# A change to a kernel

A Trainium2 kernel in Tile for eight cores. Each change is traced through the code before it is run; then its result is given, and at the end why.

## The inputs

From the reference program:

~~~python
kernel_name = 'mk_decoder_postln_d1_seqx_r4_f4fd8a'
~~~

The reference program's inputs, by name, type and shape, before any split over the cores:

~~~text
x: bfloat16 [4, 512, 512]
fside_BxS2xS2_0: bfloat16 [4, 512, 512]
ctx_1024: bfloat16 [4, 512, 256]
L0_attn_Wqkv: bfloat16 [512, 1536]
L0_attn_bqkv: bfloat16 [1536]
L0_attn_Wo: bfloat16 [512, 512]
L0_attn_bo: bfloat16 [512]
L0_ffn_gate_w: bfloat16 [16, 512]
L0_ffn_expert_bias: bfloat16 [16]
L0_ffn_w1: bfloat16 [16, 512, 352]
L0_ffn_w2: bfloat16 [16, 352, 512]
L0_ffn_w3: bfloat16 [16, 512, 352]
L0_ffn_sw1: bfloat16 [512, 704]
L0_ffn_sw2: bfloat16 [704, 512]
L0_ffn_sw3: bfloat16 [512, 704]
~~~

## The kernel

This version passes the check below.

~~~python
import numpy as np
import concourse.bass as bass
from concourse import mybir
from concourse.masks import make_identity
BF = mybir.dt.bfloat16
F32 = mybir.dt.float32
F16 = mybir.dt.float16
OP = mybir.AluOpType
AF = mybir.ActivationFunctionType
AX = mybir.AxisListType
MAGIC = 1536.0
EPS_Q = 1e-6
GROUPS = [list(range(8))]
def input_shard_spec():
    b = ("core_a", "core_b")
    return {"x": (b, None, None), "fside_BxS2xS2_0": (b, None, None), "ctx_1024": (b, None, None)}
class K:
    def __init__(self, tc, ins, outs):
        self.tc, self.nc, self.ins, self.out = tc, tc.nc, ins, outs[0]
        self.n = 0
    def ps(self, shape, dt=F32):
        self.n += 1
        return self.psum.tile(shape, dt, tag="ps", name=f"ps{self.n}")
    def t(self, shape, dt, name, bufs=None, tag=None):
        self.n += 1
        kw = {} if bufs is None else {"bufs": bufs}
        return self.pool.tile(shape, dt, name=f"{name}_{self.n}", tag=tag or f"{name}_{self.n}", **kw)
    def copy(self, out, in_, eng):
        if eng == "v":
            self.nc.vector.tensor_copy(out, in_)
        else:
            self.nc.scalar.activation(out, in_, AF.Copy)
    def ag(self, o, i):
        tc = self.tc
        with tc.collective(replica_groups=GROUPS, shared_outs=[o], sems=1) as cc:
            (recv,) = cc.sems
            inc = cc.remote_dma_broadcast_einops(o, i, remote_sem=recv, repeat="R p f -> S p R f")
            cc.wait_inc(recv, 16, acquire=[o])
def kernel(tc, ins, outs):
    nc = tc.nc
    k = K(tc, ins, outs)
    V, S, G, T = nc.vector, nc.scalar, nc.gpsimd, nc.tensor
    out = outs[0]
    hmask = np.zeros((2, 128, 256), np.float32)
    for h in range(2):
        p = np.arange(128)[:, None]
        kk = np.arange(256)[None, :]
        hmask[h] = np.where(kk <= 2 * p + h, 0.0, -30000.0)
    import ml_dtypes
    mask_d = nc.inline_tensor(hmask.astype(ml_dtypes.bfloat16), name="cmask")
    selm = np.zeros((4, 128, 8), np.float32)
    for b in range(4):
        selm[b, :, 2 * b : 2 * b + 2] = 1.0
    sel_d = nc.inline_tensor(selm, name="cselm")
    exq = np.zeros((16, 28, 128), np.float32)
    slot_of = {}
    ns = 0
    chunk_slot = []
    for c in range(44):
        es = sorted({(128 * c + p) // 352 for p in range(128)})
        key = (es[0], (128 * c) % 352 if len(es) > 1 else -1)
        if key not in slot_of:
            slot_of[key] = ns
            for p in range(128):
                exq[(128 * c + p) // 352, ns, p] = 1.0
            ns += 1
        chunk_slot.append(slot_of[key])
    NS = ns
    exp_d = nc.inline_tensor(exq[:, :NS].astype(ml_dtypes.bfloat16), name="cexp")
    pid = nc.sync.partition_id()
    par = pid % 2
    bat = pid // 2
    with tc.sbuf_pool(name="sb", bufs=1) as pool, tc.psum_pool(name="psum", bufs=8) as psum:
        k.pool, k.psum = pool, psum
        t, ps = k.t, k.ps
        xk = t([128, 4, 512], BF, "xk", tag="T4a")
        xo = t([128, 2, 512], BF, "xo")
        nc.sync.dma_start(out=xk[:], in_=ins["x"][0].rearrange("(j p) d -> p j d", p=128))
        nc.sync.dma_start(
            out=xo[:],
            in_=ins["x"].rearrange("b (t p two) d -> (b two) p t d", two=2, p=128)[bass.ds(par, 1)].rearrange("o p t d -> p (o t) d"),
        )
        wqkv = t([128, 4, 1536], BF, "wqkv", tag="T16")
        wq_v = ins["L0_attn_Wqkv"][:].rearrange("(c p) n -> p c n", p=128)
        for c in range(4):
            nc.sync.dma_start(out=wqkv[:, c, :], in_=wq_v[:, c, :])
        b12 = t([12, 128], BF, "b12")
        nc.scalar.dma_start(out=b12[:], in_=ins["L0_attn_bqkv"][:].rearrange("(c p) -> c p", p=128))
        bv = t([1, 512], BF, "bv")
        nc.scalar.dma_start(out=bv[:], in_=ins["L0_attn_bqkv"][1024:1536].rearrange("(o n) -> o n", o=1))
        bo = t([1, 512], BF, "bo")
        nc.scalar.dma_start(out=bo[:], in_=ins["L0_attn_bo"][:].rearrange("(o n) -> o n", o=1))
        maskq = t([128, 256], BF, "maskq")
        nc.sync.dma_start(out=maskq[:], in_=mask_d[bass.ds(par, 1)].rearrange("o p n -> p (o n)"))
        wo = t([128, 4, 512], BF, "wo", tag="T4d")
        nc.sync.dma_start(out=wo[:], in_=ins["L0_attn_Wo"][:].rearrange("(c p) n -> p c n", p=128))
        w1q = t([128, 4, 512], BF, "w1q", tag="w1q")
        nc.sync.dma_start(out=w1q[:], in_=ins["fside_BxS2xS2_0"][0].rearrange("(c p) n -> p c n", p=128))
        w2q = t([128, 4, 256], BF, "w2q")
        nc.sync.dma_start(out=w2q[:], in_=ins["ctx_1024"][0].rearrange("(c p) n -> p c n", p=128))
        selt = t([128, 8], F32, "selt")
        nc.sync.dma_start(out=selt[:], in_=sel_d[bass.ds(bat, 1)].rearrange("o p n -> p (o n)"))
        gw = t([16, 512], BF, "gw")
        nc.scalar.dma_start(out=gw[:], in_=ins["L0_ffn_gate_w"][:])
        eb = t([1, 16], BF, "eb")
        nc.scalar.dma_start(out=eb[:], in_=ins["L0_ffn_expert_bias"][:].rearrange("(o n) -> o n", o=1))
        SW1 = t([128, 4, 704], BF, "SW1")
        SW3 = t([128, 4, 704], BF, "SW3")
        SW2 = t([128, 6, 512], BF, "SW2")
        nc.sync.dma_start(out=SW1[:], in_=ins["L0_ffn_sw1"][:].rearrange("(c p) n -> p c n", p=128))
        nc.sync.dma_start(out=SW3[:], in_=ins["L0_ffn_sw3"][:].rearrange("(c p) n -> p c n", p=128))
        nc.sync.dma_start(out=SW2[:, 0:5, :], in_=ins["L0_ffn_sw2"][0:640, :].rearrange("(c p) n -> p c n", p=128))
        nc.sync.dma_start(out=SW2[0:64, 5, :], in_=ins["L0_ffn_sw2"][640:704, :])
        W1, W3, W2 = [], [], []
        w2v = ins["L0_ffn_w2"][:].rearrange("e i d -> (e i) d").rearrange("(c p) d -> p c d", p=128)
        for g in range(4):
            W1.append(t([128, 4, 1408], BF, "W1", bufs=3, tag="W1"))
            W3.append(t([128, 4, 1408], BF, "W3", bufs=3, tag="W3"))
            W2.append(t([128, 11, 512], BF, "W2", bufs=3, tag="W2"))
            for e in range(4):
                nc.sync.dma_start(out=W1[g][:, :, 352 * e : 352 * (e + 1)], in_=ins["L0_ffn_w1"][4 * g + e].rearrange("(c p) i -> p c i", p=128))
                nc.sync.dma_start(out=W3[g][:, :, 352 * e : 352 * (e + 1)], in_=ins["L0_ffn_w3"][4 * g + e].rearrange("(c p) i -> p c i", p=128))
            nc.sync.dma_start(out=W2[g][:, 0:6, :], in_=w2v[:, 11 * g : 11 * g + 6, :])
            nc.sync.dma_start(out=W2[g][:, 6:11, :], in_=w2v[:, 11 * g + 6 : 11 * g + 11, :])
        idb = t([128, 128], BF, "idb")
        make_identity(nc, idb[:])
        idf = t([128, 128], F32, "idf")
        make_identity(nc, idf[:])
        idh = t([128, 128], F16, "idh")
        make_identity(nc, idh[:])
        onesr = t([1, 128], BF, "onesr")
        V.memset(onesr[:], 1.0)
        onesf = t([128, 128], F32, "onesf")
        V.memset(onesf[:], 1.0)
        mhalf = t([128, 4], F32, "mhalf")
        V.memset(mhalf[:], -0.5)
        phalf = t([128, 4], F32, "phalf")
        V.memset(phalf[:], 0.5)
        magic = t([128, 1], F32, "magic")
        V.memset(magic[:], MAGIC)
        bT = t([128, 12], F32, "bT")
        p_ = ps([128, 12], BF)
        T.transpose(p_[:], b12[:], idb[0:12, 0:12])
        V.tensor_copy(bT[:], p_[:])
        xT = t([128, 4, 512], BF, "xT", tag="T4b")
        xoT = t([128, 4, 256], BF, "xoT", tag="hq1")
        for c in range(4):
            p_ = ps([128, 4, 128], BF)
            for j in range(4):
                T.transpose(p_[:, j, :], xk[:, j, 128 * c : 128 * c + 128], idb[:])
            k.copy(xT[:, c, :], p_[:].rearrange("p j n -> p (j n)"), "v" if c % 2 else "s")
        for c2 in range(2):
            p_ = ps([128, 2, 2, 128], BF)
            for ci in range(2):
                c = 2 * c2 + ci
                for j in range(2):
                    T.transpose(p_[:, ci, j, :], xo[:, j, 128 * c : 128 * c + 128], idb[:])
            k.copy(xoT[:, 2 * c2 : 2 * c2 + 2, :], p_[:].rearrange("p c j n -> p c (j n)"), "v" if c2 else "s")
        qT = t([128, 4, 256], BF, "qT", tag="hq0")
        kT = t([128, 4, 512], BF, "kT", tag="T4c")
        va = t([128, 4, 16, 33], BF, "va", tag="T7")
        V.memset(va[:, :, :, 32:33], 1.0)
        sc_q = 1.0 / float(np.sqrt(32.0))
        for c in range(4):
            p_ = ps([128, 256])
            for d in range(4):
                T.matmul(p_[:], lhsT=wqkv[:, d, 128 * c : 128 * c + 128], rhs=xoT[:, d, :], start=d == 0, stop=d == 3)
            V.tensor_scalar(qT[:, c, :], p_[:], bT[:, c : c + 1], sc_q, OP.add, OP.mult)
            p_ = ps([128, 512])
            for d in range(4):
                T.matmul(p_[:], lhsT=wqkv[:, d, 512 + 128 * c : 512 + 128 * c + 128], rhs=xT[:, d, :], start=d == 0, stop=d == 3)
            S.activation(kT[:, c, :], p_[:], AF.Identity, bias=bT[:, 4 + c : 5 + c])
        for j in range(4):
            p_ = ps([128, 512])
            for d in range(4):
                T.matmul(p_[:], lhsT=xT[:, d, 128 * j : 128 * j + 128], rhs=wqkv[:, d, 1024:1536], start=d == 0, stop=False)
            T.matmul(p_[:], lhsT=onesr[:], rhs=bv[:], start=False, stop=True)
            V.tensor_copy(va[:, j, :, 0:32], p_[:].rearrange("p (h n) -> p h n", h=16))
        ao = t([128, 2, 16, 32], BF, "ao", tag="ao")
        for tt in range(2):
            nk = 256 * (tt + 1)
            nj = nk // 128
            for h in range(16):
                c, r = h // 4, 32 * (h % 4)
                s_ = ps([128, nk])
                T.matmul(s_[:, nk - 256 :], lhsT=idb[:], rhs=maskq[:], start=True, stop=False, skip_group_check=True)
                T.matmul(s_[:], lhsT=qT[r : r + 32, c, 128 * tt : 128 * tt + 128], rhs=kT[r : r + 32, c, 0:nk], start=False, stop=True, skip_group_check=True)
                nm = t([128, 1], F32, "nm", bufs=4, tag="nm")
                V.tensor_reduce(nm[:], s_[:], AX.X, OP.max, negate=True)
                pe = t([128, 512], BF, "pe", bufs=3, tag="pe")
                S.activation(pe[:, 0:nk], s_[:], AF.Exp, bias=nm[:])
                pt_ = ps([128, 4, 128], BF)
                for j in range(nj):
                    T.transpose(pt_[:, j, :], pe[:, 128 * j : 128 * j + 128], idb[:])
                pt = t([128, 4, 128], BF, "pt", bufs=3, tag="pt")
                k.copy(pt[:, 0:nj, :], pt_[:, 0:nj, :], "v" if h % 2 else "s")
                o_ = ps([128, 33])
                for j in range(nj):
                    T.matmul(o_[:], lhsT=pt[:, j, :], rhs=va[:, j, h, :], start=j == 0, stop=j == nj - 1)
                rs = t([128, 1], F32, "rs", bufs=4, tag="rs")
                V.reciprocal(rs[:], o_[:, 32:33])
                V.tensor_scalar(ao[:, tt, h, :], o_[:, 0:32], rs[:], None, OP.mult)
        def layernorm(src_tiles, dst):
            st = t([128, 2, 6], F32, "st")
            mv = t([128, 2, 2], F32, "mv")
            rstd = t([128, 2], F32, "rstd")
            for i in range(2):
                V.bn_stats(st[:, i, :], src_tiles[i])
                V.bn_aggr(mv[:, i, :], st[:, i, :])
            ve = t([128, 2], F32, "ve")
            V.tensor_scalar(ve[:], mv[:, :, 1], 1e-5, None, OP.add)
            G.tensor_tensor(rstd[:], ve[:], mhalf[:, 0:2], OP.pow)
            for i in range(2):
                V.tensor_scalar(dst[:, i, :], src_tiles[i], mv[:, i, 0:1], rstd[:, i : i + 1], OP.subtract, OP.mult)
        aoT = t([128, 4, 256], BF, "aoT", tag="aoT")
        for c2 in range(2):
            p_ = ps([128, 2, 2, 128], BF)
            for ci in range(2):
                for j in range(2):
                    T.transpose(p_[:, ci, j, :], ao[:, j].rearrange("p h n -> p (h n)")[:, 128 * (2 * c2 + ci) : 128 * (2 * c2 + ci) + 128], idb[:])
            k.copy(aoT[:, 2 * c2 : 2 * c2 + 2, :], p_[:].rearrange("p c j n -> p c (j n)"), "v" if c2 else "s")
        x1p = t([128, 2, 512], F32, "x1p", tag="T4a")
        for tt in range(2):
            p_ = ps([128, 512])
            for c in range(4):
                T.matmul(p_[:], lhsT=aoT[:, c, 128 * tt : 128 * tt + 128], rhs=wo[:, c, :], start=c == 0, stop=False)
            T.matmul(p_[:], lhsT=onesr[:], rhs=bo[:], start=False, stop=True)
            V.tensor_tensor(x1p[:, tt, :], p_[:], xo[:, tt, :], OP.add)
        x1 = t([128, 2, 512], F32, "x1")
        layernorm([x1p[:, 0, :], x1p[:, 1, :]], x1)
        def amax_cols(src, n, nd, dt, ident, cols, tagn):
            per = 512 // (128 * n) if dt == F32 else 1024 // (128 * n)
            nch = nd // 128
            for c0 in range(0, nch, per):
                m = min(per, nch - c0)
                p_ = ps([128, m, n, 128], dt)
                for c in range(m):
                    for i in range(n):
                        T.transpose(p_[:, c, i, :], src[i][:, 128 * (c0 + c) : 128 * (c0 + c) + 128], ident[:])
                V.tensor_reduce(cols[:, c0 : c0 + m], p_[:].rearrange("p c i n -> p c (i n)"), AX.X, OP.max, apply_absolute_value=True)
        def w_inv_amax(wq, nd, tagn):
            nc4 = nd // 128
            a = t([128, nc4], F32, f"wam{tagn}")
            amax_cols([wq[:, i, :] for i in range(4)], 4, nd, BF, idb, a[:], f"w{tagn}")
            r = t([128, nc4], F32, f"wri{tagn}")
            V.tensor_scalar(r[:], a[:], EPS_Q, None, OP.max)
            V.reciprocal(r[:], r[:])
            return r
        rw1 = w_inv_amax(w1q, 512, "a")
        rw2 = w_inv_amax(w2q, 256, "b")
        def bcast_row(col, n, tagn):
            p_ = ps([128, n, 128])
            for c in range(n):
                dg = t([128, 128], F32, "dg", bufs=3, tag="dg")
                V.tensor_scalar(dg[:], idf[:], col[:, c : c + 1], None, OP.mult)
                T.matmul(p_[:, c, :], lhsT=onesf[:], rhs=dg[:], start=True, stop=True)
            return p_[:].rearrange("p a b -> p (a b)")
        def smooth_quant(xs_in, wq, rw, nd, tagn):
            nch = nd // 128
            send = t([128, nch], F32, f"send{tagn}")
            amax_cols(xs_in, 2, nd, F32, idf, send[:], f"x{tagn}")
            allm = t([128, 8, nch], F32, f"allm{tagn}")
            k.ag(allm[:], send[:])
            am = t([128, nch, 8], F32, f"amm{tagn}")
            V.tensor_tensor(am[:], allm[:].rearrange("p r c -> p c r"), selt[:].unsqueeze(1).to_broadcast([128, nch, 8]), OP.mult)
            ax = t([128, nch], F32, f"ax{tagn}")
            V.tensor_reduce(ax[:], am[:], AX.X, OP.max)
            raw = t([128, nch], F32, f"raw{tagn}")
            V.scalar_tensor_tensor(raw[:], ax[:], EPS_Q, rw[:], OP.max, OP.mult)
            sv = t([128, nch], F32, f"sv{tagn}")
            G.tensor_tensor(sv[:], raw[:], phalf[:, 0:nch], OP.pow)
            V.tensor_scalar(sv[:], sv[:], EPS_Q, None, OP.max)
            rv = t([128, nch], F32, f"rv{tagn}")
            V.reciprocal(rv[:], sv[:])
            s_row = bcast_row(sv, nch, f"s{tagn}")
            r_row = bcast_row(rv, nch, f"r{tagn}")
            scales = t([128, 6], F32, f"scl{tagn}")
            def quant(src, row, idx):
                y = t([128, nd], F32, "y", bufs=2, tag="y")
                V.tensor_tensor(y[:], src, row, OP.mult)
                mx = t([128, 1], F32, f"mx{tagn}", bufs=3, tag=f"mx{tagn}")
                V.tensor_reduce(mx[:], y[:], AX.X, OP.max, apply_absolute_value=True)
                V.tensor_scalar(scales[:, idx : idx + 1], mx[:], EPS_Q, 1.0 / 127.0, OP.max, OP.mult)
                inv = t([128, 1], F32, f"inv{tagn}", bufs=3, tag=f"inv{tagn}")
                V.reciprocal(inv[:], scales[:, idx : idx + 1])
                q = t([128, nd], F16, "q", bufs=2, tag="q")
                S.activation(q[:], y[:], AF.Identity, bias=magic[:], scale=inv[:])
                return q
            xqT = t([128, nch, 2, 128], BF, f"xqT{tagn}", tag="xqT")
            wqT = t([128, nch, 4, 128], BF, f"wqT{tagn}", tag="wqT")
            def flip(q, dstT, i, eng):
                p_ = ps([128, nch, 128], F16)
                for c in range(nch):
                    T.transpose(p_[:, c, :], q[:, 128 * c : 128 * c + 128], idh[:])
                if eng == "v":
                    V.tensor_scalar(dstT[:, :, i, :], p_[:], -MAGIC, None, OP.add)
                else:
                    S.activation(dstT[:, :, i, :], p_[:], AF.Copy, bias=-MAGIC)
            for i in range(4):
                flip(quant(wq[:, i, :], s_row, 2 + i), wqT, i, "s")
            for i in range(2):
                flip(quant(xs_in[i], r_row, i), xqT, i, "s")
            wrow = bcast_row(scales[:, 2:6], 4, f"w{tagn}")
            wr = t([128, 512], F32, "wr", tag="wr")
            S.activation(wr[:], wrow, AF.Copy)
            hs = []
            for i in range(2):
                p_ = ps([128, 512])
                for c in range(nch):
                    T.matmul(p_[:], lhsT=xqT[:, c, i, :], rhs=wqT[:, c].rearrange("p a b -> p (a b)"), start=c == 0, stop=c == nch - 1)
                h_ = t([128, 512], F32, f"hq{i}", tag=f"hq{i}")
                V.scalar_tensor_tensor(h_[:], p_[:], scales[:, i : i + 1], wr[:], OP.mult, OP.mult)
                hs.append(h_)
            return hs
        h1 = smooth_quant([x1[:, 0, :], x1[:, 1, :]], w1q, rw1, 512, "1")
        a = t([128, 2, 256], F32, "a", tag="aoT")
        for i in range(2):
            sg = t([128, 256], F32, "sg", bufs=2, tag="y")
            S.activation(sg[:], h1[i][:, 0:256], AF.Silu)
            V.tensor_tensor(a[:, i, :], sg[:], h1[i][:, 256:512], OP.mult)
        h2 = smooth_quant([a[:, 0, :], a[:, 1, :]], w2q, rw2, 256, "2")
        x2p = t([128, 2, 512], F32, "x2p", tag="T4b")
        for i in range(2):
            V.tensor_tensor(x2p[:, i, :], h2[i][:], x1[:, i, :], OP.add)
        x2 = t([128, 2, 512], F32, "x2", tag="T4d")
        layernorm([x2p[:, 0, :], x2p[:, 1, :]], x2)
        gwT = t([128, 4, 16], F32, "gwT")
        p_ = ps([128, 4, 16], BF)
        for c in range(4):
            T.transpose(p_[:, c, :], gw[:, 128 * c : 128 * c + 128], idb[0:16, 0:16])
        V.tensor_copy(gwT[:], p_[:])
        ebr = t([128, 16], F32, "ebr")
        p_ = ps([128, 16])
        T.matmul(p_[:], lhsT=onesr[:], rhs=eb[:], start=True, stop=True)
        V.tensor_copy(ebr[:], p_[:])
        x2Tf = t([128, 4, 256], F32, "x2Tf", tag="T4c")
        x2T = t([128, 4, 256], BF, "x2T", tag="w1q")
        for c2 in range(2):
            p_ = ps([128, 2, 2, 128])
            for ci in range(2):
                c = 2 * c2 + ci
                for j in range(2):
                    T.transpose(p_[:, ci, j, :], x2[:, j, 128 * c : 128 * c + 128], idf[:])
            S.activation(x2T[:, 2 * c2 : 2 * c2 + 2, :], p_[:].rearrange("p c j n -> p c (j n)"), AF.Copy)
            V.tensor_copy(x2Tf[:, 2 * c2 : 2 * c2 + 2, :], p_[:].rearrange("p c j n -> p c (j n)"))
        lg = ps([128, 2, 16])
        for j in range(2):
            for c in range(4):
                T.matmul(lg[:, j, :], lhsT=x2Tf[:, c, 128 * j : 128 * j + 128], rhs=gwT[:, c, :], start=c == 0, stop=c == 3)
        sc = t([128, 2, 16], F32, "sc")
        S.activation(sc[:], lg[:], AF.Sigmoid)
        scb = t([128, 2, 16], F32, "scb")
        V.tensor_tensor(scb[:], sc[:], ebr[:].unsqueeze(1).to_broadcast([128, 2, 16]), OP.add)
        gm = t([128, 2, 8], F32, "gm")
        V.memset(gm[:], -1e30)
        V.tensor_reduce(gm[:, :, 0:4], scb[:].rearrange("p t (g e) -> p t g e", g=4), AX.X, OP.max)
        top = t([128, 2, 8], F32, "top")
        gsel = t([128, 2, 4], F32, "gsel")
        msk = t([128, 2, 16], F32, "msk")
        sel = t([128, 2, 16], F32, "sel")
        top4 = t([128, 2, 8], F32, "top4")
        for j in range(2):
            V.max(top[:, j, :], gm[:, j, :])
            V.tensor_scalar(gsel[:, j, :], gm[:, j, 0:4], top[:, j, 1:2], 1.0, OP.is_ge, OP.subtract)
        V.scalar_tensor_tensor(
            msk[:].rearrange("p t (g e) -> p (t g) e", g=4),
            gsel[:].rearrange("p t g -> p (t g)").unsqueeze(2).to_broadcast([128, 8, 4]),
            1e30,
            scb[:].rearrange("p t (g e) -> p (t g) e", g=4),
            OP.mult,
            OP.add,
        )
        wsum = t([128, 2], F32, "wsum")
        cw = t([128, 2, 16], F32, "cw")
        for j in range(2):
            V.max(top4[:, j, :], msk[:, j, :])
            V.scalar_tensor_tensor(sel[:, j, :], msk[:, j, :], top4[:, j, 3:4], sc[:, j, :], OP.is_ge, OP.mult)
        V.tensor_reduce(wsum[:], sel[:], AX.X, OP.add)
        V.reciprocal(wsum[:], wsum[:])
        V.tensor_tensor(cw[:], sel[:], wsum[:].unsqueeze(2).to_broadcast([128, 2, 16]), OP.mult)
        cwT = t([16, 256], BF, "cwT")
        p_ = ps([16, 2, 128])
        for j in range(2):
            T.transpose(p_[:, j, :], cw[:, j, :], idf[:])
        V.tensor_copy(cwT[:], p_[:].rearrange("p j n -> p (j n)"))
        exm = t([16, NS, 128], BF, "exm", tag="T7")
        nc.gpsimd.dma_start(out=exm[:], in_=exp_d[:])
        cwB = t([128, NS, 256], BF, "cwB", tag="T16")
        yps = [psum.tile([128, 512], F32, tag="yacc", name=f"yacc{i}", bufs=2) for i in range(2)] if False else [ps([128, 512]) for _ in range(2)]
        def up(w1, w3, lo, n, cwslot):
            p_ = ps([128, 2, 256])
            for m, w in ((0, w1), (1, w3)):
                for d in range(4):
                    T.matmul(p_[0:n, m, :], lhsT=w[:, d, lo : lo + n], rhs=x2T[:, d, :], start=d == 0, stop=d == 3)
            sg = t([128, 256], BF, "sgc", bufs=3, tag="dg")
            S.activation(sg[0:n], p_[0:n, 0, :], AF.Silu)
            h_ = t([128, 256], BF, "hc", bufs=3, tag="pe")
            V.tensor_tensor(h_[0:n], p_[0:n, 1, :], sg[0:n], OP.mult)
            if cwslot is None:
                return h_
            h2_ = t([128, 256], BF, "hw", bufs=3, tag="pt")
            V.tensor_tensor(h2_[:], h_[:], cwB[:, cwslot, :], OP.mult)
            return h2_
        def down(h_, n, w, first, last):
            for j in range(2):
                T.matmul(yps[j][:], lhsT=h_[0:n, 128 * j : 128 * j + 128], rhs=w, start=first, stop=last)
        def bc(s):
            n = min(2, NS - s)
            p_ = ps([128, 2, 256])
            for i in range(n):
                T.matmul(p_[:, i, :], lhsT=exm[:, s + i, :], rhs=cwT[:], start=True, stop=True)
            S.activation(cwB[:, s : s + n, :], p_[:, 0:n, :], AF.Copy)
        work = [("s", c) for c in range(6)] + [("e", c) for c in range(44)]
        prev = None
        for idx, (kind, c) in enumerate(work):
            if kind == "s":
                n = 128 if c < 5 else 64
                cur = (up(SW1, SW3, 128 * c, n, None), n, SW2[0:n, c, :])
            else:
                if c == 0:
                    for s in range(0, NS, 2):
                        bc(s)
                cur = (up(W1[c // 11], W3[c // 11], 128 * (c % 11), 128, chunk_slot[c]), 128, W2[c // 11][:, c % 11, :])
            if prev is not None:
                down(*prev, idx == 1, False)
            prev = cur
        down(*prev, False, True)
        yo = t([128, 2, 512], F32, "yo", tag="T4a")
        for j in range(2):
            V.tensor_tensor(yo[:, j, :], yps[j][:], x2[:, j, :], OP.add)
        xf = t([128, 2, 512], BF, "xf", tag="ao")
        layernorm([yo[:, 0, :], yo[:, 1, :]], xf)
        ya = t([128, 8, 1024], BF, "ya", tag="T16")
        k.ag(ya[:], xf[:].rearrange("p t d -> p (t d)"))
        ov = out.rearrange("b (t p two) d -> b two p t d", two=2, p=128)
        for r in range(8):
            [nc.sync, nc.scalar][r % 2].dma_start(out=ov[r // 2][r % 2], in_=ya[:, r, :].rearrange("p (t d) -> p t d", t=2))
~~~

## The check

Each version is built for the chip and then run in the instruction-level simulator with its race detector on. The run must end, and the outputs must be finite and agree with the reference within bounds. A version can fail by a data race, a semaphore race, a deadlock, NaN or inf, wrong values, a read of memory that it has not written, or a refusal by the build. The simulator fills memory that was never written with NaN and refuses most reads of bytes that still belong to an earlier tile. Tile gives a tile its slot at its first write; tiles of one tag take their slots in the order in which the code first writes them, while other ready work may be reordered; a deadlock over slots is found when the kernel is built.

## Change 1, to the kernel above

~~~diff
--- before.py
+++ after.py
@@ -18,9 +18,10 @@
     def __init__(self, tc, ins, outs):
         self.tc, self.nc, self.ins, self.out = tc, tc.nc, ins, outs[0]
         self.n = 0
-    def ps(self, shape, dt=F32):
+    def ps(self, shape, dt=F32, tag="ps", bufs=None):
         self.n += 1
-        return self.psum.tile(shape, dt, tag="ps", name=f"ps{self.n}")
+        kw = {} if bufs is None else {"bufs": bufs}
+        return self.psum.tile(shape, dt, tag=tag, name=f"ps{self.n}", **kw)
     def t(self, shape, dt, name, bufs=None, tag=None):
         self.n += 1
         kw = {} if bufs is None else {"bufs": bufs}
@@ -41,13 +42,17 @@
     k = K(tc, ins, outs)
     V, S, G, T = nc.vector, nc.scalar, nc.gpsimd, nc.tensor
     out = outs[0]
-    hmask = np.zeros((2, 128, 256), np.float32)
+    import ml_dtypes
+    pp = np.arange(128)[:, None]
+    ii = np.arange(128)[None, :]
+    hm01 = np.zeros((2, 128, 2, 128), np.float32)
+    hmneg = np.zeros((2, 128, 2, 128), np.float32)
     for h in range(2):
-        p = np.arange(128)[:, None]
-        kk = np.arange(256)[None, :]
-        hmask[h] = np.where(kk <= 2 * p + h, 0.0, -30000.0)
-    import ml_dtypes
-    mask_d = nc.inline_tensor(hmask.astype(ml_dtypes.bfloat16), name="cmask")
+        own, oth = pp <= ii, pp <= ii + h - 1
+        hm01[h] = np.stack([own, oth], 1)
+        hmneg[h] = np.where(np.stack([own.T, oth.T], 1), 0.0, -30000.0)
+    hm = np.stack([hm01, hmneg], 1).astype(ml_dtypes.bfloat16)
+    mask_d = nc.inline_tensor(hm, name="cmask")
     selm = np.zeros((4, 128, 8), np.float32)
     for b in range(4):
         selm[b, :, 2 * b : 2 * b + 2] = 1.0
@@ -70,28 +75,29 @@
     pid = nc.sync.partition_id()
     par = pid % 2
     bat = pid // 2
-    with tc.sbuf_pool(name="sb", bufs=1) as pool, tc.psum_pool(name="psum", bufs=8) as psum:
-        k.pool, k.psum = pool, psum
+    with tc.sbuf_pool(name="sb", bufs=1) as pool:
+        k.pool = pool
+        psA = tc.psum_pool(name="psA", bufs=2)
+        k.psum = psA.__enter__()
+        ps2 = lambda shape, dt=F32: k.ps(shape, dt, "s2", 3)
         t, ps = k.t, k.ps
-        xk = t([128, 4, 512], BF, "xk", tag="T4a")
-        xo = t([128, 2, 512], BF, "xo")
-        nc.sync.dma_start(out=xk[:], in_=ins["x"][0].rearrange("(j p) d -> p j d", p=128))
-        nc.sync.dma_start(
-            out=xo[:],
-            in_=ins["x"].rearrange("b (t p two) d -> (b two) p t d", two=2, p=128)[bass.ds(par, 1)].rearrange("o p t d -> p (o t) d"),
-        )
+        xk = t([128, 4, 512], BF, "xk", tag="xk")
+        xv = ins["x"].rearrange("b (t p two) d -> (b two) p t d", two=2, p=128)
+        nc.sync.dma_start(out=xk[:, 0:2, :], in_=xv[bass.ds(par, 1)].rearrange("o p t d -> p (o t) d"))
+        nc.sync.dma_start(out=xk[:, 2:4, :], in_=xv[bass.ds(1 - par, 1)].rearrange("o p t d -> p (o t) d"))
+        xo = xk[:, 0:2, :]
         wqkv = t([128, 4, 1536], BF, "wqkv", tag="T16")
         wq_v = ins["L0_attn_Wqkv"][:].rearrange("(c p) n -> p c n", p=128)
-        for c in range(4):
-            nc.sync.dma_start(out=wqkv[:, c, :], in_=wq_v[:, c, :])
+        for c in range(3):
+            nc.sync.dma_start(out=wqkv[:, :, 512 * c : 512 * c + 512], in_=wq_v[:, :, 512 * c : 512 * c + 512])
         b12 = t([12, 128], BF, "b12")
         nc.scalar.dma_start(out=b12[:], in_=ins["L0_attn_bqkv"][:].rearrange("(c p) -> c p", p=128))
         bv = t([1, 512], BF, "bv")
         nc.scalar.dma_start(out=bv[:], in_=ins["L0_attn_bqkv"][1024:1536].rearrange("(o n) -> o n", o=1))
         bo = t([1, 512], BF, "bo")
         nc.scalar.dma_start(out=bo[:], in_=ins["L0_attn_bo"][:].rearrange("(o n) -> o n", o=1))
-        maskq = t([128, 256], BF, "maskq")
-        nc.sync.dma_start(out=maskq[:], in_=mask_d[bass.ds(par, 1)].rearrange("o p n -> p (o n)"))
+        mask = t([128, 2, 2, 128], BF, "mask")
+        nc.sync.dma_start(out=mask[:], in_=mask_d[bass.ds(par, 1)].rearrange("o m p a n -> p (o m) a n"))
         wo = t([128, 4, 512], BF, "wo", tag="T4d")
         nc.sync.dma_start(out=wo[:], in_=ins["L0_attn_Wo"][:].rearrange("(c p) n -> p c n", p=128))
         w1q = t([128, 4, 512], BF, "w1q", tag="w1q")
@@ -116,7 +122,7 @@
         for g in range(4):
             W1.append(t([128, 4, 1408], BF, "W1", bufs=3, tag="W1"))
             W3.append(t([128, 4, 1408], BF, "W3", bufs=3, tag="W3"))
-            W2.append(t([128, 11, 512], BF, "W2", bufs=3, tag="W2"))
+            W2.append(t([128, 11, 512], BF, "W2", bufs=2, tag="W2"))
             for e in range(4):
                 nc.sync.dma_start(out=W1[g][:, :, 352 * e : 352 * (e + 1)], in_=ins["L0_ffn_w1"][4 * g + e].rearrange("(c p) i -> p c i", p=128))
                 nc.sync.dma_start(out=W3[g][:, :, 352 * e : 352 * (e + 1)], in_=ins["L0_ffn_w3"][4 * g + e].rearrange("(c p) i -> p c i", p=128))
@@ -143,63 +149,137 @@
         T.transpose(p_[:], b12[:], idb[0:12, 0:12])
         V.tensor_copy(bT[:], p_[:])
         xT = t([128, 4, 512], BF, "xT", tag="T4b")
-        xoT = t([128, 4, 256], BF, "xoT", tag="hq1")
-        for c in range(4):
-            p_ = ps([128, 4, 128], BF)
-            for j in range(4):
-                T.transpose(p_[:, j, :], xk[:, j, 128 * c : 128 * c + 128], idb[:])
-            k.copy(xT[:, c, :], p_[:].rearrange("p j n -> p (j n)"), "v" if c % 2 else "s")
-        for c2 in range(2):
-            p_ = ps([128, 2, 2, 128], BF)
-            for ci in range(2):
-                c = 2 * c2 + ci
-                for j in range(2):
-                    T.transpose(p_[:, ci, j, :], xo[:, j, 128 * c : 128 * c + 128], idb[:])
-            k.copy(xoT[:, 2 * c2 : 2 * c2 + 2, :], p_[:].rearrange("p c j n -> p c (j n)"), "v" if c2 else "s")
+        for jj in range(2):
+            for c2 in range(2):
+                p_ = ps([128, 2, 2, 128], BF)
+                for ci in range(2):
+                    for j in range(2):
+                        c = 2 * c2 + ci
+                        T.transpose(p_[:, ci, j, :], xk[:, 2 * jj + j, 128 * c : 128 * c + 128], idb[:])
+                k.copy(xT[:, 2 * c2 : 2 * c2 + 2, 256 * jj : 256 * jj + 256], p_[:].rearrange("p c j n -> p c (j n)"), "v" if c2 else "s")
         qT = t([128, 4, 256], BF, "qT", tag="hq0")
         kT = t([128, 4, 512], BF, "kT", tag="T4c")
         va = t([128, 4, 16, 33], BF, "va", tag="T7")
         V.memset(va[:, :, :, 32:33], 1.0)
         sc_q = 1.0 / float(np.sqrt(32.0))
-        for c in range(4):
-            p_ = ps([128, 256])
+        def qk_proj(c):
+            p_ = ps2([128, 2, 512])
             for d in range(4):
-                T.matmul(p_[:], lhsT=wqkv[:, d, 128 * c : 128 * c + 128], rhs=xoT[:, d, :], start=d == 0, stop=d == 3)
-            V.tensor_scalar(qT[:, c, :], p_[:], bT[:, c : c + 1], sc_q, OP.add, OP.mult)
-            p_ = ps([128, 512])
+                T.matmul(p_[:, 0, 0:256], lhsT=wqkv[:, d, 128 * c : 128 * c + 128], rhs=xT[:, d, 0:256], start=d == 0, stop=d == 3)
+            V.tensor_scalar(qT[:, c, :], p_[:, 0, 0:256], bT[:, c : c + 1], sc_q, OP.add, OP.mult)
             for d in range(4):
-                T.matmul(p_[:], lhsT=wqkv[:, d, 512 + 128 * c : 512 + 128 * c + 128], rhs=xT[:, d, :], start=d == 0, stop=d == 3)
-            S.activation(kT[:, c, :], p_[:], AF.Identity, bias=bT[:, 4 + c : 5 + c])
-        for j in range(4):
+                T.matmul(p_[:, 1, :], lhsT=wqkv[:, d, 512 + 128 * c : 512 + 128 * c + 128], rhs=xT[:, d, :], start=d == 0, stop=d == 3)
+            if c % 2:
+                V.tensor_scalar(kT[:, c, :], p_[:, 1, :], bT[:, 4 + c : 5 + c], None, OP.add)
+            else:
+                S.activation(kT[:, c, :], p_[:, 1, :], AF.Identity, bias=bT[:, 4 + c : 5 + c])
+        def v_proj(j):
             p_ = ps([128, 512])
             for d in range(4):
                 T.matmul(p_[:], lhsT=xT[:, d, 128 * j : 128 * j + 128], rhs=wqkv[:, d, 1024:1536], start=d == 0, stop=False)
             T.matmul(p_[:], lhsT=onesr[:], rhs=bv[:], start=False, stop=True)
             V.tensor_copy(va[:, j, :, 0:32], p_[:].rearrange("p (h n) -> p h n", h=16))
         ao = t([128, 2, 16, 32], BF, "ao", tag="ao")
-        for tt in range(2):
-            nk = 256 * (tt + 1)
-            nj = nk // 128
-            for h in range(16):
-                c, r = h // 4, 32 * (h % 4)
-                s_ = ps([128, nk])
-                T.matmul(s_[:, nk - 256 :], lhsT=idb[:], rhs=maskq[:], start=True, stop=False, skip_group_check=True)
-                T.matmul(s_[:], lhsT=qT[r : r + 32, c, 128 * tt : 128 * tt + 128], rhs=kT[r : r + 32, c, 0:nk], start=False, stop=True, skip_group_check=True)
-                nm = t([128, 1], F32, "nm", bufs=4, tag="nm")
-                V.tensor_reduce(nm[:], s_[:], AX.X, OP.max, negate=True)
-                pe = t([128, 512], BF, "pe", bufs=3, tag="pe")
-                S.activation(pe[:, 0:nk], s_[:], AF.Exp, bias=nm[:])
-                pt_ = ps([128, 4, 128], BF)
-                for j in range(nj):
-                    T.transpose(pt_[:, j, :], pe[:, 128 * j : 128 * j + 128], idb[:])
-                pt = t([128, 4, 128], BF, "pt", bufs=3, tag="pt")
-                k.copy(pt[:, 0:nj, :], pt_[:, 0:nj, :], "v" if h % 2 else "s")
-                o_ = ps([128, 33])
-                for j in range(nj):
-                    T.matmul(o_[:], lhsT=pt[:, j, :], rhs=va[:, j, h, :], start=j == 0, stop=j == nj - 1)
-                rs = t([128, 1], F32, "rs", bufs=4, tag="rs")
-                V.reciprocal(rs[:], o_[:, 32:33])
-                V.tensor_scalar(ao[:, tt, h, :], o_[:, 0:32], rs[:], None, OP.mult)
+        rl = t([128, 2, 16], F32, "rl")
+        m01 = mask[:, 0]
+        pts = {}
+        def scores(c, cc):
+            for rp in range(2):
+                s_ = ps2([128, 2, 512])
+                for ri in range(2):
+                    r = 32 * (2 * rp + ri)
+                    for a in range(2):
+                        T.matmul(s_[:, ri, 256 * a : 256 * a + 256], lhsT=kT[r : r + 32, c, 256 * a : 256 * a + 128], rhs=qT[r : r + 32, c, :], start=True, stop=True)
+                pt = t([128, 2, 2, 2, 128], BF, "pt1", bufs=4, tag="pt1")
+                S.activation(pt[:].rearrange("p r a b n -> p r (a b n)"), s_[:], AF.Exp)
+                V.tensor_tensor(pt[:, :, :, 0, :], pt[:, :, :, 0, :], m01.unsqueeze(1).to_broadcast([128, 2, 2, 128]), OP.mult)
+                pts[(c, rp)] = pt
+        def late(cp):
+            for rp in range(2):
+                s_ = ps2([128, 2, 2, 2, 128])
+                for ri in range(2):
+                    r = 32 * (2 * rp + ri)
+                    for ci in range(2):
+                        for a in range(2):
+                            c = 2 * cp + ci
+                            T.matmul(s_[:, ri, ci, a, :], lhsT=kT[r : r + 32, c, 256 * a + 128 : 256 * a + 256], rhs=qT[r : r + 32, c, 128:256], start=True, stop=True)
+                pt = t([128, 2, 2, 2, 128], BF, "pt2", bufs=3, tag="pt2")
+                S.activation(pt[:].rearrange("p r c a n -> p (r c a n)"), s_[:].rearrange("p r c a n -> p (r c a n)"), AF.Exp)
+                v = pt[:].rearrange("p r c a n -> p (r c) a n")
+                V.tensor_tensor(v, v, m01.unsqueeze(1).to_broadcast([128, 4, 2, 128]), OP.mult)
+                pts[("l", cp, rp)] = pt
+        def av(cp):
+            for tt in range(2):
+                o_ = ps([128, 8, 33])
+                for hh in range(8):
+                    ci, rr = hh // 4, hh % 4
+                    h = 8 * cp + hh
+                    p1, p2 = pts[(2 * cp + ci, rr // 2)], pts[("l", cp, rr // 2)]
+                    blocks = [(p1[:, rr % 2, a, tt, :], va[:, 2 * a, h, :]) for a in range(2)]
+                    if tt:
+                        blocks += [(p2[:, rr % 2, ci, a, :], va[:, 2 * a + 1, h, :]) for a in range(2)]
+                    for i, (l_, r_) in enumerate(blocks):
+                        T.matmul(o_[:, hh, :], lhsT=l_, rhs=r_, start=i == 0, stop=i == len(blocks) - 1)
+                rv_ = rl[:, tt, 8 * cp : 8 * cp + 8]
+                V.reciprocal(rv_, o_[:, :, 32])
+                V.tensor_tensor(ao[:, tt, 8 * cp : 8 * cp + 8, :], o_[:, :, 0:32], rv_.unsqueeze(2).to_broadcast([128, 8, 32]), OP.mult)
+        qk_proj(0)
+        scores(0, 0)
+        qk_proj(1)
+        scores(1, 0)
+        late(0)
+        qk_proj(2)
+        for j in range(4):
+            v_proj(j)
+        scores(2, 1)
+        av(0)
+        qk_proj(3)
+        scores(3, 1)
+        late(1)
+        av(1)
+        ok = t([128, 32], F32, "ok")
+        okc = t([128, 1], F32, "okc")
+        rlf = rl[:].rearrange("p a h -> p (a h)")
+        V.tensor_scalar(ok[:], rlf, 1e20, None, OP.is_lt)
+        V.scalar_tensor_tensor(ok[:], rlf, 1e-30, ok[:], OP.is_gt, OP.mult)
+        V.tensor_reduce(okc[:], ok[:], AX.X, OP.add)
+        def attention_true_max():
+            for tt in range(2):
+                nj = 2 * (tt + 1)
+                for h in range(16):
+                    c, r = h // 4, 32 * (h % 4)
+                    s_ = ps([128, nj, 128])
+                    n = 0
+                    for jb in range(tt + 1):
+                        for a in range(2):
+                            T.matmul(s_[:, n, :], lhsT=qT[r : r + 32, c, 128 * tt : 128 * tt + 128], rhs=kT[r : r + 32, c, 256 * a + 128 * jb : 256 * a + 128 * jb + 128], start=True, stop=True)
+                            n += 1
+                    sm = t([128, 4, 128], F32, "sm", bufs=4, tag="pt1")
+                    if tt:
+                        V.tensor_copy(sm[:, 0:2, :], s_[:, 0:2, :])
+                    V.tensor_tensor(sm[:, nj - 2 : nj, :], s_[:, nj - 2 : nj, :], mask[:, 1], OP.add)
+                    nm = t([128, 1], F32, "nm", bufs=2, tag="nm")
+                    V.tensor_reduce(nm[:], sm[:, 0:nj, :], AX.XY, OP.max, negate=True)
+                    pe = t([128, 4, 128], BF, "pe", bufs=4, tag="pt1")
+                    S.activation(pe[:, 0:nj, :], sm[:, 0:nj, :], AF.Exp, bias=nm[:])
+                    pt_ = ps([128, 4, 128], BF)
+                    for j in range(nj):
+                        T.transpose(pt_[:, j, :], pe[:, j, :], idb[:])
+                    pt = t([128, 4, 128], BF, "ptf", bufs=3, tag="pt2")
+                    V.tensor_copy(pt[:, 0:nj, :], pt_[:, 0:nj, :])
+                    o_ = ps([128, 33])
+                    for j in range(nj):
+                        T.matmul(o_[:], lhsT=pt[:, j, :], rhs=va[:, 2 * (j % 2) + j // 2, h, :], start=j == 0, stop=j == nj - 1)
+                    rs = t([128, 1], F32, "rs", bufs=2, tag="rs")
+                    V.reciprocal(rs[:], o_[:, 32:33])
+                    V.tensor_scalar(ao[:, tt, h, :], o_[:, 0:32], rs[:], None, OP.mult)
+        psA.__exit__(None, None, None)
+        psB = tc.psum_pool(name="psB", bufs=8)
+        k.psum = psB.__enter__()
+        okp = ps([1, 1])
+        T.matmul(okp[:], lhsT=okc[:], rhs=onesf[:, 0:1], start=True, stop=True)
+        flag = t([1, 1], mybir.dt.int32, "flag")
+        V.tensor_scalar(flag[:], okp[:], 4095.5, None, OP.is_lt)
         def layernorm(src_tiles, dst):
             st = t([128, 2, 6], F32, "st")
             mv = t([128, 2, 2], F32, "mv")
@@ -213,21 +293,9 @@
             for i in range(2):
                 V.tensor_scalar(dst[:, i, :], src_tiles[i], mv[:, i, 0:1], rstd[:, i : i + 1], OP.subtract, OP.mult)
         aoT = t([128, 4, 256], BF, "aoT", tag="aoT")
-        for c2 in range(2):
-            p_ = ps([128, 2, 2, 128], BF)
-            for ci in range(2):
-                for j in range(2):
-                    T.transpose(p_[:, ci, j, :], ao[:, j].rearrange("p h n -> p (h n)")[:, 128 * (2 * c2 + ci) : 128 * (2 * c2 + ci) + 128], idb[:])
-            k.copy(aoT[:, 2 * c2 : 2 * c2 + 2, :], p_[:].rearrange("p c j n -> p c (j n)"), "v" if c2 else "s")
         x1p = t([128, 2, 512], F32, "x1p", tag="T4a")
-        for tt in range(2):
-            p_ = ps([128, 512])
-            for c in range(4):
-                T.matmul(p_[:], lhsT=aoT[:, c, 128 * tt : 128 * tt + 128], rhs=wo[:, c, :], start=c == 0, stop=False)
-            T.matmul(p_[:], lhsT=onesr[:], rhs=bo[:], start=False, stop=True)
-            V.tensor_tensor(x1p[:, tt, :], p_[:], xo[:, tt, :], OP.add)
         x1 = t([128, 2, 512], F32, "x1")
-        layernorm([x1p[:, 0, :], x1p[:, 1, :]], x1)
+        send1 = t([128, 4], F32, "send1")
         def amax_cols(src, n, nd, dt, ident, cols, tagn):
             per = 512 // (128 * n) if dt == F32 else 1024 // (128 * n)
             nch = nd // 128
@@ -246,8 +314,28 @@
             V.tensor_scalar(r[:], a[:], EPS_Q, None, OP.max)
             V.reciprocal(r[:], r[:])
             return r
+        def post_attn():
+            for c2 in range(2):
+                p_ = ps([128, 2, 2, 128], BF)
+                for ci in range(2):
+                    for j in range(2):
+                        T.transpose(p_[:, ci, j, :], ao[:, j].rearrange("p h n -> p (h n)")[:, 128 * (2 * c2 + ci) : 128 * (2 * c2 + ci) + 128], idb[:])
+                k.copy(aoT[:, 2 * c2 : 2 * c2 + 2, :], p_[:].rearrange("p c j n -> p c (j n)"), "v" if c2 else "s")
+            for tt in range(2):
+                p_ = ps([128, 512])
+                for c in range(4):
+                    T.matmul(p_[:], lhsT=aoT[:, c, 128 * tt : 128 * tt + 128], rhs=wo[:, c, :], start=c == 0, stop=False)
+                T.matmul(p_[:], lhsT=onesr[:], rhs=bo[:], start=False, stop=True)
+                V.tensor_tensor(x1p[:, tt, :], p_[:], xo[:, tt, :], OP.add)
+            layernorm([x1p[:, 0, :], x1p[:, 1, :]], x1)
+            amax_cols([x1[:, 0, :], x1[:, 1, :]], 2, 512, F32, idf, send1[:], "x1")
         rw1 = w_inv_amax(w1q, 512, "a")
         rw2 = w_inv_amax(w2q, 256, "b")
+        post_attn()
+        bad = nc.values_load(flag[0:1, 0:1], engines=[mybir.EngineType.PE, mybir.EngineType.DVE, mybir.EngineType.Activation, mybir.EngineType.Pool, mybir.EngineType.SP], min_val=0, max_val=1)
+        with tc.If(bad > 0):
+            attention_true_max()
+            post_attn()
         def bcast_row(col, n, tagn):
             p_ = ps([128, n, 128])
             for c in range(n):
@@ -255,10 +343,11 @@
                 V.tensor_scalar(dg[:], idf[:], col[:, c : c + 1], None, OP.mult)
                 T.matmul(p_[:, c, :], lhsT=onesf[:], rhs=dg[:], start=True, stop=True)
             return p_[:].rearrange("p a b -> p (a b)")
-        def smooth_quant(xs_in, wq, rw, nd, tagn):
+        def smooth_quant(xs_in, wq, rw, nd, tagn, send=None):
             nch = nd // 128
-            send = t([128, nch], F32, f"send{tagn}")
-            amax_cols(xs_in, 2, nd, F32, idf, send[:], f"x{tagn}")
+            if send is None:
+                send = t([128, nch], F32, f"send{tagn}")
+                amax_cols(xs_in, 2, nd, F32, idf, send[:], f"x{tagn}")
             allm = t([128, 8, nch], F32, f"allm{tagn}")
             k.ag(allm[:], send[:])
             am = t([128, nch, 8], F32, f"amm{tagn}")
@@ -287,7 +376,7 @@
                 S.activation(q[:], y[:], AF.Identity, bias=magic[:], scale=inv[:])
                 return q
             xqT = t([128, nch, 2, 128], BF, f"xqT{tagn}", tag="xqT")
-            wqT = t([128, nch, 4, 128], BF, f"wqT{tagn}", tag="wqT")
+            wqT = t([128, nch, 4, 128], BF, f"wqT{tagn}", tag="xk")
             def flip(q, dstT, i, eng):
                 p_ = ps([128, nch, 128], F16)
                 for c in range(nch):
@@ -312,7 +401,7 @@
                 V.scalar_tensor_tensor(h_[:], p_[:], scales[:, i : i + 1], wr[:], OP.mult, OP.mult)
                 hs.append(h_)
             return hs
-        h1 = smooth_quant([x1[:, 0, :], x1[:, 1, :]], w1q, rw1, 512, "1")
+        h1 = smooth_quant([x1[:, 0, :], x1[:, 1, :]], w1q, rw1, 512, "1", send1)
         a = t([128, 2, 256], F32, "a", tag="aoT")
         for i in range(2):
             sg = t([128, 256], F32, "sg", bufs=2, tag="y")
@@ -386,7 +475,7 @@
         exm = t([16, NS, 128], BF, "exm", tag="T7")
         nc.gpsimd.dma_start(out=exm[:], in_=exp_d[:])
         cwB = t([128, NS, 256], BF, "cwB", tag="T16")
-        yps = [psum.tile([128, 512], F32, tag="yacc", name=f"yacc{i}", bufs=2) for i in range(2)] if False else [ps([128, 512]) for _ in range(2)]
+        yps = [ps([128, 512]) for _ in range(2)]
         def up(w1, w3, lo, n, cwslot):
             p_ = ps([128, 2, 256])
             for m, w in ((0, w1), (1, w3)):
@@ -435,3 +524,4 @@
         ov = out.rearrange("b (t p two) d -> b two p t d", two=2, p=128)
         for r in range(8):
             [nc.sync, nc.scalar][r % 2].dma_start(out=ov[r // 2][r % 2], in_=ya[:, r, :].rearrange("p (t d) -> p t d", t=2))
+        psB.__exit__(None, None, None)
~~~

### Trace

1. Hunks in order.
   - `ps` gains `tag` and `bufs`.
   - `cmask` becomes a 2x2x128x2x128 table of 0/1 and 0/-30000.
   - The PSUM pool splits into `psA` (tag "ps" x2, tag "s2" x3), then `psB` (x8).
   - `xk` holds own-parity and other-parity tokens, and `xo` is a slice of it. `wqkv` loads by column blocks. `maskq` becomes `mask`.
   - `W2` drops from 3 slots to 2.
   - `xT` is rebuilt, `xoT` goes, and q/k/v become functions.
   - Attention becomes key-major with no max subtraction (tags "pt1" x4, "pt2" x3). A check builds `flag`.
   - `attention_true_max` and `post_attn` rerun under `tc.If(bad > 0)`.
   - `send1` is passed into `smooth_quant`. `wqT` moves to tag "xk". `yps` is simplified, and `psB` is closed at the end.

2. Mask table. `np.stack([own, oth], 1)` is (128,2,128), and stacking both tables at axis 1 gives (h, m, p, a, n). The DMA view "o m p a n -> p (o m) a n" is [128,2,2,128], the shape of `mask`.
   Token number is 256t+2p+two. Own key p against query i needs p<=i. For the other parity, h=0 needs 2p+1<=2i, so p<=i-1; h=1 needs 2p<=2i+1, so p<=i. `pp <= ii + h - 1` gives both. The negative table uses `.T`, which is query-major as the fallback needs.

3. Token layout. `xk[:, 0:2]` is parity `par` with t=0,1, and `xk[:, 2:4]` is parity `1 - par`. `xT` column 256*jj+128*j+n is therefore (own/other, t, n), and the q columns 0:256 are own tokens. `va` index j follows: 0 own t0, 1 own t1, 2 other t0, 3 other t1. `1 - par` is a register expression with the constant on the left; no printed line shows it accepted, so a small doubt stays.

4. PSUM space. "s2" tiles are [128,2,512] F32, 4096 B, two banks, times 3 = 6 banks. "ps" x2 adds 2, so exactly 8. `o_` is 8*33*4 = 1056 B, within one bank. `psA.__exit__` comes before `psB` takes its 8 banks, and `k.ps` reads `self.psum` at call time, so `attention_true_max`, called later, uses `psB`.

5. Do matmuls from different row tiles meet in one bank? In `scores`, r = 32*(2*rp+ri), and `ri` picks the 512-column bank. Both `a` writes in a bank share r. In `late`, ri again picks the bank, and the four (ci,a) writes share r. Different row tiles therefore hit different banks inside a tile, and the Trainium skill's PSUM page names a clash only for the same bank.

6. Accumulation flags. Each score matmul is a one-shot start/stop, so clearing the bank's bits harms nothing. In `av`, head hh runs its 2 or 4 matmuls to stop before hh+1 starts. The start of hh+1 clears bits only, on a finished group, and columns are disjoint (33 each). In `qk_proj` the q group is in bank 0 and the k group in bank 1.

7. Contents of `av`. Head h=8cp+hh: c=2cp+ci, rr=h%4, rp=rr//2, ri=rr%2. `p1[:, rr%2, a, tt, :]` pairs with `va[:, 2*a, h]`, the t0 keys. For tt=1, `p2[:, rr%2, ci, a]` pairs with `va[:, 2*a+1, h]`, the t1 keys. First trip h=0, tt=0: two blocks, both masked by `pt[:, :, :, 0, :]`. Last h=15, tt=1: p1 from (3,1) unmasked, and p2 from ("l",1,1) masked. The sums match causal attention.

8. Slots of "pt1". scores(0) and scores(1) fill all 4. `scores(2, 1)` is written before `av(0)`, so its first pt needs a slot that only `av(0)` frees. Does this cycle? `av(0)` needs pt1 tiles 1-4, pt2 tiles 1-2, `va` and a "ps" slot. None depends on scores(2), whose pending `s_` tiles take only "s2" slots. It may be scheduled past the blocked Exp, so the fifth slot opens. `late(1)` wants pt2 tiles 3 and 4; three slots hold one and `av(0)` frees the rest. No cycle.

9. Operand legality. The mask multiply has three free dims, SBUF on both sides, bf16, in place with an identical pattern. The Exp reads two adjacent banks in one instruction, which the Trainium skill's advanced-details page allows. `V.reciprocal(rv_, o_[:, :, 32])` has one PSUM input. The multiply into `ao` has one PSUM and one SBUF input. GpSimd gets no PSUM operand.

10. The flag. `rl` is written for tt 0,1 and cp 0,1, so all 32 columns exist. `ok` is 1 in range; `okc` is 32 per partition, and the matmul gives 4096. `is_lt 4095.5` yields 0 when all is well. An Exp overflow would leave inf*0 = NaN on the way. The drawn inputs are not printed; that depends on scores near 88, far above a normal decoder's scale.

11. The branch. `post_attn` runs unconditionally first, so `aoT`, `x1p`, `x1`, `send1` are written either way. The fallback reads `qT`, `kT`, `va`, `mask`, `xo`. Their tags are reused by `h_`, `x2Tf`, `exm` and `wqT`, all first written after the If. `sm` is F32 [128,4,128] = 2048 B, the pt1 size; `pe` fits too. With tt=0, nj=2 and `sm[:, 0:2]` is written by the add; with tt=1 the copy fills 0:2 and the add 2:4.

12. Could the If block weight DMAs? `W1[3]` is written before the If, but its slot frees only in the expert loop after it. An If is one scheduling unit, so a blocked DMA outside may be placed after it. Were it a full code-order boundary this would deadlock; nothing printed says so. `W2[2]` waits for `W2[0]`, last read in `down` of c=10, and is needed at c=22, so two slots suffice.

13. Space in bytes.
   - Weights: W1 33792, W3 33792, W2 22528, SW 17408.
   - T16 16384 (`ya`), T7 7168 (NS=28), pt1 8192, pt2 6144.
   - Eight 4096 buffers (xk, T4a-d, w1q, x1, y) 32768.
   - Six 2048 (hq0, hq1, ao, aoT, xqT, wr) 12288, plus w2q 2048 and q 2048.
   - pe, pt, dg 4608; rows and gw 4352 with `mask`; identities and ones 1792; other small tiles about 4350.
   - The sum is about 209,660 against 212,992. The old layout had the third W2 slot, `xo`, a separate `wqT` and wider pe/pt, and was larger.

14. Weighing. No certain fault was found. The riskiest new access is `wqT` writing over `xk`, which the residual reads twice; the second reader, `post_attn` inside the If, is written before `smooth_quant`, and Tile's release of `xk` depends on all its accessors. The remaining doubts are the If beside slot-blocked DMAs, and the builder's handling of `1 - par` and `values_load`. The forecast is a pass.

Verdict before the run: it passes the check (chance of passing: 77 in 100).

### Result

The version passed the check.

## Why change 1 passed

A near version was refused by the build:

~~~text
ValueError: Not enough space for pool "sb" with 223.71875 kb per partition, max_allocated=0 in MemoryType.SB. There was 207.8740234375 kb per partition left
Pool allocated at kernel.py:93
~~~

From that version to this one:

~~~diff
--- before.py
+++ after.py
@@ -123,5 +123,5 @@
             W1.append(t([128, 4, 1408], BF, "W1", bufs=3, tag="W1"))
             W3.append(t([128, 4, 1408], BF, "W3", bufs=3, tag="W3"))
-            W2.append(t([128, 11, 512], BF, "W2", bufs=3, tag="W2"))
+            W2.append(t([128, 11, 512], BF, "W2", bufs=2, tag="W2"))
             for e in range(4):
                 nc.sync.dma_start(out=W1[g][:, :, 352 * e : 352 * (e + 1)], in_=ins["L0_ffn_w1"][4 * g + e].rearrange("(c p) i -> p c i", p=128))
@@ -255,5 +255,5 @@
                             T.matmul(s_[:, n, :], lhsT=qT[r : r + 32, c, 128 * tt : 128 * tt + 128], rhs=kT[r : r + 32, c, 256 * a + 128 * jb : 256 * a + 128 * jb + 128], start=True, stop=True)
                             n += 1
-                    sm = t([128, 4, 128], F32, "sm", bufs=1, tag="sm")
+                    sm = t([128, 4, 128], F32, "sm", bufs=4, tag="pt1")
                     if tt:
                         V.tensor_copy(sm[:, 0:2, :], s_[:, 0:2, :])
@@ -261,10 +261,10 @@
                     nm = t([128, 1], F32, "nm", bufs=2, tag="nm")
                     V.tensor_reduce(nm[:], sm[:, 0:nj, :], AX.XY, OP.max, negate=True)
-                    pe = t([128, 4, 128], BF, "pe", bufs=1, tag="pe1")
+                    pe = t([128, 4, 128], BF, "pe", bufs=4, tag="pt1")
                     S.activation(pe[:, 0:nj, :], sm[:, 0:nj, :], AF.Exp, bias=nm[:])
                     pt_ = ps([128, 4, 128], BF)
                     for j in range(nj):
                         T.transpose(pt_[:, j, :], pe[:, j, :], idb[:])
-                    pt = t([128, 4, 128], BF, "ptf", bufs=1, tag="pt1f")
+                    pt = t([128, 4, 128], BF, "ptf", bufs=3, tag="pt2")
                     V.tensor_copy(pt[:, 0:nj, :], pt_[:, 0:nj, :])
                     o_ = ps([128, 33])
@@ -377,5 +377,5 @@
                 return q
             xqT = t([128, nch, 2, 128], BF, f"xqT{tagn}", tag="xqT")
-            wqT = t([128, nch, 4, 128], BF, f"wqT{tagn}", tag="wqT")
+            wqT = t([128, nch, 4, 128], BF, f"wqT{tagn}", tag="xk")
             def flip(q, dstT, i, eng):
                 p_ = ps([128, nch, 128], F16)
~~~

The place closest to breaking was the space in pool "sb". The near version asked for 223.71875 kb per partition with 207.8740234375 kb left, so the builder refused it. That rule comes from the message: all slots of a pool must fit together.

The differing lines remove:
- one `W2` slot: 11*512*2 = 11264 B
- tag "sm": 4*128*4 = 2048 B
- tags "pe1" and "pt1f": 1024 B each
- tag "wqT": 4*4*128*2 = 4096 B

Together this is 19456 B, or 19 kb. The version shown should then need 204.71875 kb, 209632 B of 212863 B, leaving 3231 B. The builder prints no total for a build that fits, so this is a subtraction.

`tag="pt1"`, `tag="pt2"` and `tag="xk"` add nothing, because those slots already exist at 2048, 2048 and 4096 B. By the same count, undoing the `W2` line alone, or the `wqT` line alone, would exceed the limit again (not run).

The sharing is sound. The attention tiles of "pt1" and "pt2" are last read in `av`, before the If. The last read of `xk` is through `xo` in `post_attn`. `W2[2]` is first needed at chunk 22, after the last use of `W2[0]`.

On a chip. No chip run of this version is shown, and a pass in the simulator leaves that open.

The trace in hindsight. The forecast was right, and step 13 decided it by adding the pool in bytes: "about 209,660" lies 28 B from the 209632 B that the message implies. One figure there is false: "against 212,992". The message gives 207.8740234375 kb, which is 212863 B, so the margin is 3231 B; the conclusion stands. Its claim that the old layout was larger recounts correctly, by a little over 1 kb.

The pass settles step 3's doubt over `1 - par` and step 14's over `values_load` for this build. It also settles step 12's doubt for this build: the slot-blocked weight DMAs written before the If do not deadlock with it. Where those DMAs were placed relative to the If is not shown. Step 10 rested on inputs that are not printed, so whether the fallback arm ever ran is not shown.

To carry over. When a change adds pool tags to a nearly full SBUF pool, multiply each tag's largest tile by its `bufs`, add all tags, and compare with the builder's printed limit. For each tag reused to save space, find the earlier tile's last read, those inside an If included.
